# A change to a kernel

A Trainium2 kernel in raw Bass. Each change is traced through the code before it is run; then its result is given, and at the end why.

## The inputs

From the reference program:

~~~python
kernel_name = 'mk_adaln_d1_jaxref_r4_bb4f68'
~~~

The reference program's inputs, by name, type and shape:

~~~text
L0_attn_x: float32 [8, 2048, 256]
L0_attn_Wq: float32 [256, 1024]
L0_attn_Wk: float32 [256, 1024]
L0_attn_Wv: float32 [256, 1024]
L0_attn_Wo: float32 [1024, 256]
L0_attn_Wa: float32 [256, 16]
L0_attn_ba: float32 [16]
L0_ffn_gate_W: float32 [256, 8]
L0_ffn_gate_b: float32 [8]
L0_ffn_expert_W: float32 [8, 256, 256]
L0_ffn_expert_b: float32 [8, 256]
L0_c: float32 [8, 256]
L0_wmod: float32 [256, 1536]
~~~

## The kernel

This version passes the check below. Parts that the changes do not touch are left out, as marked.

~~~python
import concourse.bass as bass
from concourse import mybir
from contextlib import ExitStack
F32 = mybir.dt.float32
F32R = mybir.dt.float32r
ALU = mybir.AluOpType
ACT = mybir.ActivationFunctionType
AX_X = mybir.AxisListType.X
BATCH, SEQ, D = 8, 2048, 256
HEADS, DH = 16, 64
P_DIM = HEADS * DH
EXPERTS = 8
# ... lines 13 to 19 left out
CH = 128
NCH = 4
GT = CH * NCH
NG = BATCH * SEQ // GT
GPB = SEQ // GT
KT = D // 128
PAIRS = HEADS // 2
PT = P_DIM // 128
VW = DH + 1
LO = 32
ROWS = LO + HEADS
ROWS_A = 64
def after(eng, sem, count):
    if isinstance(count, int) and count <= 0:
        return
    eng.wait_ge(sem, count)
def exists(T):
    return not isinstance(T, int) or 0 <= T < NG
def unit(T, u, ahead):
    Tn, p = (T, u + ahead) if u + ahead < PAIRS else (T + 1, u + ahead - PAIRS)
    return Tn, p, Tn * PAIRS + p
# ... lines 41 to 50 left out
    for T in (-1, 0, 1):
# ... lines 52 to 57 left out
    for T in (NG - 2, NG - 1):
# ... lines 59 to 61 left out
def expert_groups(eng, group):
    group(-2, GPB - 2)
    group(-1, GPB - 1)
    for T in range(GPB):
        group(T, T)
    with eng.Fori(1, BATCH - 1) as b:
        for s in range(GPB):
            group(b * GPB + s, s)
    for T in range(NG - GPB, NG):
        group(T, T % GPB)
def adaln_block(nc, x, Wq, Wk, Wv, Wo, Wa, ba, gate_W, gate_b, expert_W, expert_b, c, wmod, out):
    tokens = x.rearrange("b (g c p) d -> (b g) p c d", p=CH, c=NCH)
    out_tokens = out.rearrange("b (g c p) d -> (b g) p c d", p=CH, c=NCH)
    x1_dram = nc.dram_tensor("x1_dram", [NG, CH, NCH, D], F32, kind="Internal").ap()
    gates_dram = nc.dram_tensor("gates_dram", [2, BATCH, D], F32, kind="Internal").ap()
    with ExitStack() as keep:
        mod = keep.enter_context(nc.sbuf_tensor("mod", [128, 4, KT, BATCH], F32))
        ident = keep.enter_context(nc.sbuf_tensor("ident", [128, 128], F32))
        bank = [keep.enter_context(nc.psum_tensor(f"bank{i}", [128, 512], F32)) for i in range(8)]
        attention_phase(nc, tokens, Wq, Wk, Wv, Wo, Wa, ba, c, wmod, x1_dram, gates_dram, mod, ident, bank)
        expert_phase(nc, x1_dram, gates_dram, gate_W, gate_b, expert_W, expert_b, out_tokens, mod, ident, bank)
def attention_phase(nc, tokens, Wq, Wk, Wv, Wo, Wa, ba, c, wmod, x1_dram, gates_dram, mod, ident, bank):
    with ExitStack() as ctx:
        def sb(name, shape, dt=F32):
            return ctx.enter_context(nc.sbuf_tensor(name, shape, dt))
        def sem(name):
            return ctx.enter_context(nc.semaphore(name))
# ... lines 89 to 91 left out
        wo_hi, wo_lo = (sb("wo_" + h, [128, PT, D], F32R) for h in ("hi", "lo"))
        wa = sb("wa", [128, KT, HEADS])
        ba2 = sb("ba2", [128, HEADS])
        ga = sb("ga", [128, BATCH, D])
        eye4 = sb("eye4", [128, NCH, CH])
        head_sel = sb("head_sel", [ROWS, HEADS, DH], F32R)
        head_sel32 = sb("head_sel32", [ROWS, HEADS])
        zero_row = sb("zero_row", [HEADS, CH])
# ... lines 100 to 104 left out
        x_res = sb("x_res", [128, NCH, D])
        xn = sb("xn", [128, NCH, D])
        stats = sb("stats", [128, NCH, 6])
        mean_var = sb("mean_var", [128, NCH, 2])
        var_eps = sb("var_eps", [128, NCH])
        rstd = sb("rstd", [128, NCH])
        h32 = sb("h32", [128, KT, GT])
        h_hi = [sb(f"h_hi{i}", [128, KT, GT], F32R) for i in range(2)]
        h_lo = [sb(f"h_lo{i}", [128, KT, GT], F32R) for i in range(2)]
        v_sb = sb("v_sb", [128, NCH, HEADS, VW])
        a_tok = sb("a_tok", [128, NCH, HEADS])
# ... lines 116 to 126 stand in the diff
        p_sb = sb("p_sb", [128, 2, 2, GT])
        kd_sb = sb("kd_sb", [128, NCH, 128])
        s_mid = sb("s_mid", [128, 2, NCH - 1, 2 * VW])
        carry = sb("carry", [128, 2, PAIRS, 2 * VW])
        den = sb("den", [128, 2, NCH])
        rden = sb("rden", [128, 2, NCH])
# ... lines 133 to 136 left out
        Q, K, SA, SB, KTR, NUM0, NUM1, DENSE = bank
        S = [SA, SB]
        U = [KTR[:, ch * 2 * VW:(ch + 1) * 2 * VW] for ch in range(NCH - 1)] + [NUM0[:, 0:2 * VW]]
        NUM = [NUM0, NUM1]
        wmod_loaded = sem("wmod_loaded"); small_loaded = sem("small_loaded"); w_loaded = [sem(f"w_loaded{i}") for i in range(5)]
        hi_split = sem("hi_split"); lo_split = sem("lo_split")
        consts_ready = sem("consts_ready"); carry_ready = sem("carry_ready"); ones_ready = sem("ones_ready"); fills = sem("fills")
        silu_e = sem("silu_e"); silu_step = sem("silu_step"); silu_ps = sem("silu_ps"); siluT_ready = sem("siluT_ready")
        mod_ps = sem("mod_ps"); mod_ready = sem("mod_ready"); gates_step = sem("gates_step")
        gates_stored = sem("gates_stored"); ga_loaded = sem("ga_loaded"); ba_ready = sem("ba_ready")
        x_loaded = sem("x_loaded"); res_loaded = sem("res_loaded"); x1_stored = sem("x1_stored")
        ln_step = sem("ln_step"); var_ready = sem("var_ready"); rstd_ready = sem("rstd_ready"); xn_ready = sem("xn_ready")
        hT_ps = sem("hT_ps"); h32_ready = sem("h32_ready"); h_hi_ready = sem("h_hi_ready"); h_lo_ready = sem("h_lo_ready")
        z_ps = sem("z_ps"); zb_ready = sem("zb_ready"); z_exp = sem("z_exp"); a_step = sem("a_step"); a_split = sem("a_split"); a_ready = sem("a_ready")
        arow_ps = sem("arow_ps"); az_ready = sem("az_ready")
        lam_step = sem("lam_step"); lam_hi_ready = sem("lam_hi_ready"); lam_ready = sem("lam_ready")
# ... lines 153 to 160 stand in the diff
        ktr_ps = sem("ktr_ps"); kd_ready = sem("kd_ready")
        u_ps = sem("u_ps"); state_step = sem("state_step"); entry_clamped = sem("entry_clamped")
        num_ps = sem("num_ps"); den_step = sem("den_step"); o_ready = sem("o_ready")
        oT_ps = sem("oT_ps"); oT_hi_ready = sem("oT_hi_ready"); oT_lo_ready = sem("oT_lo_ready")
        def wide(t, dims):
            return t.rearrange(f"p {dims} -> p ({dims})")
# ... lines 167 to 171 left out
        big_w = [(Wq, w_hi["wq"], w_lo["wq"], v_flat[:, 0:W]), (Wv, w_hi["wv"], w_lo["wv"], v_flat[:, W:2 * W]),
                 (Wk, w_hi["wk"], w_lo["wk"], p_flat[:, 0:W]),
                 (Wo[0:P_DIM // 2], wo_hi[:, 0:PT // 2, :], wo_lo[:, 0:PT // 2, :], wide(x_res[:, :, :], "c d")),
# ... lines 175 to 181 left out
        def _(sp):
# ... lines 183 to 186 left out
            for half in range(2):
                sp.dma_start(wmod_half[half], wm[:, :, half * 3 * D:(half + 1) * 3 * D]).then_inc(wmod_loaded, 16)
            sp.dma_start(x_in[:, :, :], tokens[0]).then_inc(x_loaded, 16)
            for n, (src, _, _, raw) in enumerate(big_w):
                if n == WK:
                    sp.wait_ge(mod_ps, 1)
                rows = src.rearrange("(k p) n -> p k n", p=128)
                sp.dma_start(raw.rearrange("p (k n) -> p k n", n=src.shape[1]), rows).then_inc(w_loaded[n], 16)
# ... lines 195 to 198 left out
            def step(T, s, u):
                if u == 0 and exists(T - 1):
                    after(sp, x1_ready, T * 2)
                    sp.dma_start(x1_dram[bass.ds(T - 1, 1)].rearrange("g p c d -> (g p) c d"), x_res[:, :, :])\
                      .then_inc(x1_stored, 16)
                if u == 0 and exists(T):
                    if isinstance(T, int) and T == 0:
                        sp.wait_ge(lo_split, WO0 + 1)
                    after(sp, x1_stored, T * 16)
                    sp.dma_start(x_res[:, :, :], tokens[bass.ds(T, 1)].rearrange("g p c d -> (g p) c d"))\
                      .then_inc(res_loaded, 16)
# ... lines 210 to 216 left out
        def _(pool):
# ... lines 218 to 230 left out
            pool.affine_select(out=eye4[:, :, :], in_=eye4[:, :, :], compare_op=ALU.not_equal, fill=1.0, base=0,
                               pattern=[[0, NCH], [-1, CH]], channel_multiplier=1).then_inc(consts_ready, 1)
            pool.affine_select(out=head_sel32[:, :], in_=head_sel32[:, :], compare_op=ALU.not_equal, fill=1.0,
                               base=0, pattern=[[-1, HEADS]], channel_multiplier=1).then_inc(fills, 1)
            pool.wait_ge(fills, 6)
            pool.affine_select(out=head_sel32[:, :], in_=head_sel32[:, :], compare_op=ALU.not_equal, fill=1.0,
                               base=-LO, pattern=[[-1, HEADS]], channel_multiplier=1).then_inc(consts_ready, 1)
            pool.wait_ge(mod_ps, 1)
            pool.memset(carry[:, :, :, :], 0.0).then_inc(carry_ready, 1)
            def h_low(T, s, kt):
# ... lines 241 to 261 stand in the diff
                    pool.wait_ge(lo_split, WV + 1)
# ... lines 263 to 269 stand in the diff
            act.wait_ge(small_loaded, 16 * SMALL)
            act.activation(c_e, c_sb, ACT.Exp, scale=-1.0).then_inc(silu_e, 1)
            def split_weight(n):
                _, hi, _, raw = big_w[n]
                act.wait_ge(w_loaded[n], 16)
                act.activation(wide(hi[:, :, :], "k n"), raw, ACT.Copy).then_inc(hi_split, 1)
            def v_out(T, half, ch):
                act.wait_ge(v_ps, T * 8 + half * NCH + ch + 1)
                hs = half * (HEADS // 2)
                act.activation(v_sb[:, ch, hs:hs + HEADS // 2, 0:DH],
                               DENSE[:, :].rearrange("p (h d) -> p h d", d=DH), ACT.Copy).then_inc(v_ready, 1)
            def h_out(T, s, kt):
# ... lines 282 to 290 left out
                act.activation(h_hi[s][:, kt, :], h32[:, kt, :], ACT.Copy).then_inc(h_hi_ready, 1)
            def dense_out(T, s, u, part):
# ... lines 293 to 297 left out
                if job == "a":
                    act.wait_ge(arow_ps, of + 1)
                    after(act, abc_ps, ((of - 1) * PAIRS + PAIRS - 1) * 2)
                    act.activation(az[so][:, :, :].rearrange("r c i -> r (c i)"), DENSE[0:ROWS, :], ACT.Copy)\
                       .then_inc(az_ready, 1)
            def step(T, s, u):
                Tb, _, b = unit(T, u, 1)
                Ta, _, a = unit(T, u, 2)
                if exists(Tb):
                    act.wait_ge(decay_ready, 2 * b + 2)
                    act.wait_ge(ktr_ps, b + 1)
                    for ch in range(NCH):
                        for hd in range(2):
                            ins = act.activation(kd_sb[:, ch, hd * DH:(hd + 1) * DH],
                                                 KTR[:, ch * CH + hd * DH:ch * CH + (hd + 1) * DH], ACT.Copy,
                                                 scale=decay[:, hd, (ch + 1) * CH - 1:(ch + 1) * CH])
                    ins.then_inc(kd_ready, 1)
                if exists(Ta):
# ... lines 316 to 327 stand in the diff
                    act.wait_ge(zb_ready, T + 2)
                    act.activation(a_tok[:, :, :], a_tok[:, :, :], ACT.Exp, scale=-1.0).then_inc(z_exp, 1)
                dense_out(T, s, u, 1)
                if isinstance(T, int) and T == -1:
                    for n in SPLIT_AT.get(u, ()):
                        split_weight(n)
                if exists(T):
                    n = T * PAIRS + u
                    act.wait_ge(oT_ps, n + 1)
# ... lines 337 to 343 stand in the diff
        def _(pe):
            pe.wait_ge(consts_ready, 8)
            pe.wait_ge(silu_step, 3)
            for kt in range(KT):
                mm = pe.transpose(DENSE[:, kt * BATCH:(kt + 1) * BATCH], c_e[:, kt * 128:(kt + 1) * 128],
                                  ident[0:BATCH, 0:BATCH])
# ... lines 350 to 373 left out
            def project(Tn, sn, p, w, dst, done):
# ... lines 375 to 378 left out
            def h_job(T, kt):
                after(pe, v_ready, (T - 1) * 8 + 7 + kt)
# ... lines 381 to 384 left out
                for ch in range(NCH):
                    mm = pe.transpose(DENSE[:, ch * CH:(ch + 1) * CH], xn[:, ch, kt * 128:(kt + 1) * 128], ident[:, :])
# ... lines 387 to 423 left out
            def wo_job(T, j):
                if j == 0:
                    after(pe, v_ready, T * 8 + (12 if exists(T + 1) else 8))
                    pe.wait_ge(oT_lo_ready, T * PAIRS + PAIRS)
                    if isinstance(T, int) and T == 0:
                        pe.wait_ge(lo_split, WO1 + 1)
                else:
                    pe.wait_ge(wo_scaled, T * 2 + 1)
# ... lines 432 to 449 left out
            def step(T, s, u):
                n = T * PAIRS + u
                Tb, pb, b = unit(T, u, 1)
                Ta, pa, a = unit(T, u, 2)
                sa = s if u + 2 < PAIRS else 1 - s
                if exists(Tb):
                    pe.wait_ge(q_ready, b + 1)
                    pe.wait_ge(k_ready, b + 1)
                    pe.wait_ge(decay_ready, 2 * b + 2)
                    for ch in range(NCH):
                        tok = slice(ch * CH, (ch + 1) * CH)
                        for hd in range(2):
                            rows = slice(hd * DH, (hd + 1) * DH)
# ... lines 463 to 465 left out
                    after(pe, state_step, b * 8 - 2)
                    for ch in range(NCH):
                        mm = pe.transpose(KTR[:, ch * CH:(ch + 1) * CH], k_sb[:, ch * CH:(ch + 1) * CH], ident[:, :])
                    mm.then_inc(ktr_ps, 1)
                if exists(Ta):
                    pe.wait_ge(h_lo_ready, Ta * 2 + 2)
                    if isinstance(Ta, int) and a == 0:
                        pe.wait_ge(lo_split, WK + 1)
                    after(pe, qs_ready, a)
                    project(Ta, sa, pa, "wq", Q, q_ps)
                dense_job(T, s, u, 0)
                if exists(Ta):
                    pe.wait_ge(az_ready, Ta + 1)
                    after(pe, p_ready, 2 * a)
                    for hd in range(2):
                        hcol = head_sel[:, 2 * pa + hd, 0:1]
                        pe.matmul(S[hd][:, :], hcol.to_broadcast([ROWS, 128]),
                                  az[sa][:, :, :].rearrange("r c i -> r (c i)"),
                                  start=True, stop=True).then_inc(abc_ps, 1)
                    after(pe, oT_lo_ready, a - 2)
                    project(Ta, sa, pa, "wk", K, k_ps)
                def states(chunks):
                    for ch in chunks:
                        mm = pe.matmul(U[ch], kd_sb[:, ch, :], v_sb[:, ch, 2 * pb:2 * pb + 2, :], start=True, stop=True)
                    mm.then_inc(u_ps, 1)
                if exists(Tb):
                    pe.wait_ge(kd_ready, b + 1)
                    if isinstance(Tb, int) and b == 0:
                        pe.wait_ge(ones_ready, 1)
                    pe.wait_ge(v_ready, Tb * 8 + (NCH if pb < PAIRS // 2 else 2 * NCH))
                    states(range(NCH - 1))
                if exists(T):
# ... lines 498 to 500 left out
                    after(pe, o_ready, 2 * n)
                    for ch in range(NCH):
                        tok = slice(ch * CH, (ch + 1) * CH)
                        state = carry[:, s, u, :] if ch == 0 else s_mid[:, u % 2, ch - 1, :]
                        at = (ch % 2) * 2 * VW
                        num = NUM[ch // 2]
                        pe.matmul(num[:, at:at + 2 * VW], qs_sb[:, u % 2, tok], state, start=True, stop=False)
                        for hd in range(2):
                            mm = pe.matmul(num[:, at + hd * VW:at + (hd + 1) * VW], p_sb[:, u % 2, hd, tok],
                                           v_sb[:, ch, 2 * u + hd, :], start=False, stop=(hd == 1))
                        if ch % 2:
# ... lines 512 to 520 stand in the diff
                    for ch in (2 * half, 2 * half + 1):
                        mm = pe.transpose(K[:, ch * CH:(ch + 1) * CH], o_sb[:, ch, :], ident[:, :])
# ... lines 523 to 529 stand in the diff
                    states(range(NCH - 1, NCH))
                if exists(T):
                    transpose_o(1).then_inc(oT_ps, 1)
            attention_steps(pe, step)
        @block.vector
        def _(dve):
            dve.wait_ge(silu_e, 1)
            dve.tensor_scalar(c_e, c_e, 1.0, None, ALU.add).then_inc(silu_step, 1)
            dve.wait_ge(silu_step, 1)
            dve.reciprocal(c_e, c_e).then_inc(silu_step, 1)
            dve.wait_ge(silu_step, 2)
            dve.tensor_tensor(c_e, c_e, c_sb, ALU.mult).then_inc(silu_step, 1)
            dve.tensor_scalar(ba2[:, :], ba2[:, :], DECAY_BIAS_SHIFT, None, ALU.add).then_inc(ba_ready, 1)
            dve.wait_ge(silu_ps, 1)
            dve.tensor_copy(silu_t[:, :, :], DENSE[:, 0:KT * BATCH].rearrange("p (k b) -> p k b", b=BATCH))\
# ... lines 545 to 551 stand in the diff
            for m in range(MOD_A):
                dve.tensor_scalar(mod[:, m, :, :], mods[:, m, :, :], float(m % 2), None, ALU.add)\
                   .then_inc(mod_ready, 1)
            g_ps = SB[0:BATCH, :].rearrange("b (s d) -> b s d", s=2)
            dve.tensor_scalar(gates_sign, g_ps, 0.0, 2.0, ALU.is_ge, ALU.mult).then_inc(gates_step, 1)
            dve.tensor_scalar(gates, g_ps, -1.0, None, ALU.mult).then_inc(gates_step, 1)
# ... lines 558 to 560 left out
            dve.scalar_tensor_tensor(gates, gates_sign, -1.0, gates, ALU.add, ALU.mult).then_inc(gates_step, 1)
            def split_weight(n):
                _, hi, lo, raw = big_w[n]
                dve.wait_ge(hi_split, n + 1)
                dve.tensor_tensor(wide(lo[:, :, :], "k n"), raw, wide(hi[:, :, :], "k n").bitcast(F32), ALU.subtract)\
                   .then_inc(lo_split, 1)
            def wo_out(T, s, j):
# ... lines 568 to 571 left out
                after(dve, x1_ready, T * 2)
                gb = ga[:, bass.ds(b, 1), :].to_broadcast([128, 2, D])
                dve.tensor_tensor(xn[:, 2 * j:2 * j + 2, :], DENSE[:, :].rearrange("p (c d) -> p c d", d=D), gb,
                                  ALU.mult).then_inc(wo_scaled, 1)
            def ln_stats(T):
                dve.wait_ge(x_loaded, T * 16 + 16)
                for ch in range(NCH):
                    dve.bn_stats(stats[:, ch, :], x_in[:, ch, :]).then_inc(ln_step, 1)
                dve.wait_ge(ln_step, T * 8 + NCH)
                dve.sem_inc(stats_seen)
                for ch in range(NCH):
                    dve.bn_aggr(mean_var[:, ch, :], stats[:, ch, :]).then_inc(ln_step, 1)
                dve.wait_ge(ln_step, T * 8 + 8)
                dve.tensor_scalar(var_eps[:, :].unsqueeze(2), mean_var[:, :, 1:2], LN_EPS, None, ALU.add)\
                   .then_inc(var_ready, 1)
            def ln_apply(T):
                dve.wait_ge(rstd_ready, T + 1)
                after(dve, x1_ready, T * 2 - 2)
                for ch in range(NCH):
                    ins = dve.tensor_scalar(xn[:, ch, :], x_in[:, ch, :], mean_var[:, ch, 0:1], rstd[:, ch:ch + 1],
                                            ALU.subtract, ALU.mult)
                ins.then_inc(xn_ready, 1)
            def z_out(T):
                dve.wait_ge(z_ps, T + 1)
                dve.wait_ge(ba_ready, 1)
                dve.tensor_tensor(a_tok[:, :, :], DENSE[:, 0:NCH * HEADS].rearrange("p (c h) -> p c h", h=HEADS),
                                  ba2[:, :].unsqueeze(1).to_broadcast([128, NCH, HEADS]), ALU.add).then_inc(zb_ready, 1)
            def sigmoid(T):
                dve.wait_ge(z_exp, T + 1)
                dve.tensor_scalar(a_tok[:, :, :], a_tok[:, :, :], 1.0, None, ALU.add).then_inc(a_step, 1)
                after(dve, arow_ps, T)
                dve.wait_ge(a_step, T * 3 + 1)
                a, hi, lo = (a_cols[:, :, at:at + HEADS] for at in (ROWS_A, 0, LO))
                dve.reciprocal(a.bitcast(F32), a_tok[:, :, :]).then_inc(a_step, 1)
                dve.wait_ge(a_step, T * 3 + 2)
                dve.tensor_copy(hi, a.bitcast(F32)).then_inc(a_step, 1)
                dve.wait_ge(a_step, T * 3 + 3)
                dve.tensor_tensor(lo, a.bitcast(F32), hi.bitcast(F32), ALU.subtract).then_inc(a_split, 1)
                dve.wait_ge(a_split, T + 1)
                dve.memset(a_cols[0:1, :, 0:ROWS].bitcast(F32), 0.0).then_inc(a_ready, 1)
            def decay_products(T):
                dve.wait_ge(arow_ps, T + 1)
                after(dve, lam_ready, T)
                for ch in range(NCH):
                    tok = slice(ch * CH, (ch + 1) * CH)
                    dve.tensor_tensor_scan(lam_row[:, tok], DENSE[ROWS_A:ROWS_A + HEADS, tok], zero_row[:, :], 1.0,
                                           ALU.mult, ALU.add).then_inc(lam_step, 1)
# ... lines 619 to 626 left out
            def chain(Tb, sb_, pb, b, ch, hd):
                entry = carry[:, sb_, pb, :]
                nb = pb % 2
                if ch == 0 and hd == 0:
                    if sb_ == 0 and not (isinstance(Tb, int) and Tb == 0):
                        i = Tb >> 1
                        dve.wait_ge(state_step, (b - PAIRS + 1) * 8)
                        dve.tensor_scalar(entry, entry, bound[:, bass.ds(i, 1)], neg_bound[:, bass.ds(i, 1)],
                                          ALU.min, ALU.max).then_inc(entry_clamped, 1)
                        dve.wait_ge(entry_clamped, Tb * (PAIRS // 2) - PAIRS + pb + 1)
                    if isinstance(Tb, int) and b == 0:
                        dve.wait_ge(carry_ready, 1)
                    dve.wait_ge(lam_end_ready, b + 1)
                    dve.wait_ge(u_ps, 2 * b + 1)
                if ch == NCH - 1 and hd == 0:
                    dve.wait_ge(u_ps, 2 * b + 2)
                src = entry if ch == 0 else s_mid[:, nb, ch - 1, :]
                dst = s_mid[:, nb, ch, :] if ch < NCH - 1 else carry[:, 1 - sb_, pb, :]
                rows = slice(hd * DH, (hd + 1) * DH)
                cols = slice(hd * VW, (hd + 1) * VW)
                if ch:
                    dve.wait_ge(state_step, b * 8 + ch * 2 + hd - 1)
                dve.scalar_tensor_tensor(dst[rows, cols], src[rows, cols], lam_end[rows, nb, ch:ch + 1], U[ch][rows, cols],
                                         ALU.mult, ALU.add).then_inc(state_step, 1)
            def step(T, s, u):
                n = T * PAIRS + u
                Tb, pb, b = unit(T, u, 1)
                Ta, pa, a = unit(T, u, 2)
                nb = (u + 1) % 2
                na = u % 2
                sb_ = s if u + 1 < PAIRS else 1 - s
                if exists(Tb):
                    for hd in range(2):
                        dve.wait_ge(s_ps, 2 * b + hd + 1)
                        dve.wait_ge(decay_ready, 2 * b + hd + 1)
                        dve.tensor_tensor(p_sb[:, nb, hd, :], S[hd][:, :], decay[:, hd, :], ALU.mult)\
# ... lines 663 to 671 stand in the diff
                if exists(Ta):
                    after(dve, kd_ready, a)
                    for hd in range(2):
# ... lines 675 to 705 stand in the diff
                    dve.wait_ge(lam_ps, a + 1)
                    dve.tensor_copy(lam_end[:, na, :].unsqueeze(2),
                                    Q[:, :].rearrange("p (c i) -> p c i", i=CH)[:, :, CH - 1:CH]).then_inc(lam_end_ready, 1)
                    dve.wait_ge(q_ready, a + 1)
                    if isinstance(Ta, int) and a == 0:
                        dve.wait_ge(lo_split, WO1 + 1)
                    dve.tensor_tensor(qs_sb[:, na, :], Q[:, :], q_sb[:, :], ALU.mult).then_inc(qs_ready, 1)
                dense_out(T, s, u, 1)
                if exists(Tb):
                    for hd in range(2):
                        chain(Tb, sb_, pb, b, NCH - 1, hd)
# ... lines 717 to 719 left out
                if exists(T):
                    dve.wait_ge(oT_hi_ready, n + 1)
                    dve.tensor_tensor(oT_lo[:, u, :], K[:, :], oT_hi[:, u, :].bitcast(F32), ALU.subtract)\
                       .then_inc(oT_lo_ready, 1)
            attention_steps(dve, step)
def expert_phase(nc, x1_dram, gates_dram, gate_W, gate_b, expert_W, expert_b, out_tokens, mod, ident, bank):
    EW = EXPERTS * D
    EB = 512 // D
    BLOCKS = 2 * EXPERTS // EB
    EB_ROWS = 2 * LO + EXPERTS
    BLOCK_ADDS = 2 * EB
    with ExitStack() as ctx:
        def sb(name, shape, dt=F32):
            return ctx.enter_context(nc.sbuf_tensor(name, shape, dt))
        def sem(name):
            return ctx.enter_context(nc.semaphore(name))
        ew_hi, ew_lo = (sb("ew_" + h, [128, KT, EXPERTS, D], F32R) for h in ("hi", "lo"))
# ... lines 737 to 744 left out
        x1 = [sb(f"x1_{i}", [128, NCH, D]) for i in range(GPB)]
        xn = sb("xn2", [128, NCH, D])
        stats = sb("stats2", [128, NCH, 6])
# ... lines 748 to 750 left out
        h32 = sb("h32_2", [128, KT, GT])
        h_hi = [sb(f"h2_hi{i}", [128, KT, GT], F32R) for i in range(2)]
        h_lo = [sb(f"h2_lo{i}", [128, KT, GT], F32R) for i in range(2)]
        sc, p, first, second, tmp = (sb(n, [128, NCH, EXPERTS]) for n in ("sc", "prob", "first", "second", "tmp"))
# ... lines 755 to 761 left out
        loaded = sem("e_loaded"); ew_loaded = [sem(f"ew_loaded{i}") for i in range(EXPERTS // EB)]; gb_loaded = sem("gb_loaded"); hi_split = sem("e_hi_split"); lo_split = sem("e_lo_split")
        fills = sem("e_fills")
        x1_loaded = [sem(f"x1_loaded{i}") for i in range(GPB)]
        out_stored = [sem(f"out_stored{i}") for i in range(GPB)]
        ln_step = sem("ln2_step"); var_ready = sem("var2_ready"); rstd_ready = sem("rstd2_ready"); xn_ready = sem("xn2_ready")
        hT_ps = sem("h2T_ps"); h32_ready = sem("h2_32_ready"); h_hi_ready = sem("h2_hi_ready"); h_lo_ready = sem("h2_lo_ready")
        stats_seen = sem("stats2_seen"); sums_seen = sem("sums_seen")
        gate_ps = sem("gate_ps"); route_step = sem("route_step"); route_exp_in = sem("route_exp_in"); route_exp = sem("route_exp"); total_ready = sem("total_ready")
        comb_ready = sem("comb_ready"); combT_ps = sem("combT_ps"); combT_ready = sem("combT_ready")
        comb_hi = sem("comb_hi"); comb_zero = sem("comb_zero"); comb_split = sem("comb_split")
        bias_ps = sem("bias_ps"); acc_ready = sem("acc_ready"); eb_hi = sem("eb_hi"); eb_ready = sem("eb_ready")
        y_ps = sem("y_ps"); y_added = sem("y_added"); scaled = sem("scaled"); result_ready = sem("result_ready")
        ROUTE = 20
        ROUTE_BLOCK = 3
        ADDS = BLOCKS * BLOCK_ADDS
# ... lines 777 to 780 left out
        def _(sp):
            def load(T, s):
                after(sp, out_stored[s], (T - s) * (16 // GPB))
                sp.dma_start(x1[s][:, :, :], x1_dram[bass.ds(T, 1)].rearrange("g p c d -> (g p) c d"))\
                  .then_inc(x1_loaded[s], 16)
            load(0, 0)
            sp.wait_ge(fills, 2 + EXPERTS)
            for at in (0, LO, 2 * LO):
                sp.dma_start(eb_raw[at:at + EXPERTS, :], expert_b).then_inc(loaded, 16)
# ... lines 790 to 796 left out
            def store(T, s):
                sp.wait_ge(result_ready, T * 2 + 2)
                sp.dma_start(out_tokens[bass.ds(T, 1)].rearrange("g p c d -> (g p) c d"), x1[s][:, :, :])\
                  .then_inc(out_stored[s], 16)
            def group(T, s):
                if exists(T - 1):
                    store(T - 1, (s - 1) % GPB)
                if exists(T + 3) and not (isinstance(T, int) and T + 3 < 2):
                    load(T + 3, (s + 3) % GPB)
            expert_groups(sp, group)
            store(NG - 1, (NG - 1) % GPB)
            for s in range(GPB):
                sp.wait_ge(out_stored[s], 16 * NG // GPB)
        @block.gpsimd
        def _(pool):
# ... lines 812 to 816 left out
            def result(T, s, pair):
                b = batch_row(T)
                if isinstance(T, int) and T == 0:
                    pool.wait_ge(gb_loaded, 16)
                pool.wait_ge(y_added, T * ADDS + (pair + 1) * (ADDS // 2))
                pool.sem_inc(sums_seen)
                a = acc[s % 2][:, 2 * pair:2 * pair + 2, :]
                rows = x1[s][:, 2 * pair:2 * pair + 2, :]
                pool.tensor_tensor(a, a, gb[:, bass.ds(b, 1), :].to_broadcast([128, 2, D]), ALU.mult).then_inc(scaled, 1)
# ... lines 826 to 836 stand in the diff
        def _(act):
            act.wait_ge(loaded, 16 * 5)
            act.activation(eb[:, :], eb_raw[:, :], ACT.Copy).then_inc(eb_hi, 1)
            def group(T, s):
                if exists(T):
                    for j in range(2):
                        act.wait_ge(bias_ps, T * 2 + j + 1)
                        after(act, result_ready, (T - 2) * 2 + j + 1)
                        act.activation(acc[s % 2][:, 2 * j:2 * j + 2, :], BIAS[j][:, :].rearrange("p (c d) -> p c d", d=D),
                                       ACT.Copy).then_inc(acc_ready, 1)
                if not exists(T + 1):
                    return
                Tn, sn = T + 1, (s + 1) % 2
                b = batch_row(Tn)
                after(act, h_lo_ready, Tn * 2)
                after(act, gate_ps, Tn)
                for kt in range(KT):
                    act.wait_ge(hT_ps, Tn * 2 + kt + 1)
                    act.activation(h32[:, kt, :], HT[:, :], ACT.Identity, bias=mod[:, 2, kt, bass.ds(b, 1)],
                                   scale=mod[:, 3, kt, bass.ds(b, 1)]).then_inc(h32_ready, 1)
                    act.wait_ge(h32_ready, Tn * 2 + kt + 1)
                    act.activation(h_hi[sn][:, kt, :], h32[:, kt, :], ACT.Copy).then_inc(h_hi_ready, 1)
                act.wait_ge(route_exp_in, Tn + 1)
                act.activation(p[:, :, :], sc[:, :, :], ACT.Exp).then_inc(route_exp, 1)
                if isinstance(T, int) and T == -1:
                    for q in range(EXPERTS // EB):
                        act.wait_ge(ew_loaded[q], 16 * EB)
                        act.activation(piece(ew_hi, q), piece(ew_raw, q), ACT.Copy).then_inc(hi_split, 1)
                act.wait_ge(combT_ps, Tn + 1)
                after(act, bias_ps, Tn * 2)
                act.activation(combT[:, :], GATE[0:EB_ROWS, :], ACT.Copy).then_inc(combT_ready, 1)
            expert_groups(act, group)
        @block.tensor
        def _(pe):
            pe.wait_ge(loaded, 16 * 5)
            def y_block(T, s, j):
# ... lines 873 to 877 left out
                for i in range(2):
                    y = Y[2 * (j % 2) + i]
                    tok = slice((2 * pair + i) * CH, (2 * pair + i + 1) * CH)
                    after(pe, y_added, T * ADDS + (j - 1) * BLOCK_ADDS - 1 + i)
# ... lines 882 to 886 left out
            def transpose_h(Tn, kt):
                pe.wait_ge(xn_ready, Tn + 1)
# ... lines 889 to 892 left out
            def gate(Tn):
                pe.wait_ge(h32_ready, Tn * 2 + 2)
# ... lines 895 to 900 left out
            def transpose_comb(Tn):
                pe.wait_ge(comb_split, Tn * 2 + 2)
# ... lines 903 to 905 left out
            def biases(T):
# ... lines 907 to 909 left out
                after(pe, acc_ready, T * 2)
                for j in range(2):
                    for i in range(2):
                        ch = 2 * j + i
                        mm = pe.matmul(BIAS[j][:, i * D:(i + 1) * D], combT[:, ch * CH:(ch + 1) * CH], eb[:, :],
# ... lines 915 to 932 left out
        def _(dve):
            dve.wait_ge(fills, 2 + EXPERTS)
            dve.wait_ge(loaded, 16 * 5)
            lo_rows = slice(2 * LO, EB_ROWS)
# ... lines 937 to 940 left out
            def add(T, s, m):
                j, k = m // BLOCK_ADDS, m % BLOCK_ADDS
# ... lines 943 to 946 left out
                a = acc[s % 2][:, 2 * pair + i, :]
                if e == 0:
                    dve.wait_ge(acc_ready, T * 2 + pair + 1)
                else:
                    dve.wait_ge(y_added, T * ADDS + m - 1)
# ... lines 952 to 961 stand in the diff
                for ch in range(NCH):
                    dve.bn_aggr(mean_var[:, ch, :], stats[:, ch, :]).then_inc(ln_step, 1)
                dve.wait_ge(ln_step, Tn * 8 + 8)
                dve.tensor_scalar(var_eps[:, :].unsqueeze(2), mean_var[:, :, 1:2], LN_EPS, None, ALU.add)\
                   .then_inc(var_ready, 1)
            def ln_apply(Tn, xs):
                dve.wait_ge(rstd_ready, Tn + 1)
                after(dve, hT_ps, Tn * 2)
                for ch in range(NCH):
                    ins = dve.tensor_scalar(xn[:, ch, :], x1[xs][:, ch, :], mean_var[:, ch, 0:1], rstd[:, ch:ch + 1],
                                            ALU.subtract, ALU.mult)
                ins.then_inc(xn_ready, 1)
            def h_low(Tn, sn):
                for kt in range(KT):
                    dve.wait_ge(h_hi_ready, Tn * 2 + kt + 1)
                    dve.tensor_tensor(h_lo[sn][:, kt, :], h32[:, kt, :], h_hi[sn][:, kt, :].bitcast(F32), ALU.subtract)\
                       .then_inc(h_lo_ready, 1)
            def route(Tn, sn, between):
                count = [0]
                def counted(ins):
# ... lines 982 to 984 left out
                    dve.wait_ge(route_step, Tn * ROUTE + count[0])
# ... lines 986 to 988 left out
                s_, p_, f1, f2, t_ = (t[:, :, :] for t in (sc, p, first, second, tmp))
                dve.wait_ge(gate_ps, Tn + 1)
                counted(dve.tensor_tensor(s_, GATE[:, 0:NCH * EXPERTS].rearrange("p (c e) -> p c e", e=EXPERTS),
                                          gbias[:, :].unsqueeze(1).to_broadcast([128, NCH, EXPERTS]), ALU.add))
# ... lines 993 to 995 left out
                dve.wait_ge(route_exp, Tn + 1)
                counted(dve.tensor_reduce(red[:, 1, :], p_, AX_X, ALU.add))
# ... lines 998 to 1004 left out
                counted(dve.scalar_tensor_tensor(t_, f1, -2.0, p_, ALU.mult, ALU.add))
# ... lines 1006 to 1010 left out
                counted(dve.tensor_tensor(f1, f1, f2, ALU.add))
                counted(dve.scalar_tensor_tensor(t_, p_, W_THRES, f1, ALU.max, ALU.mult))
                counted(dve.tensor_reduce(red[:, 7, :], t_, AX_X, ALU.add))
                assert count[0] == ROUTE
                dve.reciprocal(red[:, 0, :], red[:, 7, :]).then_inc(total_ready, 1)
                dve.wait_ge(total_ready, Tn + 1)
                dve.scalar_tensor_tensor(comb[sn][:, :, :], t_, 1.0 / TOP_K, per_expert(red[:, 0, :]), ALU.mult, ALU.mult)\
                   .then_inc(comb_ready, 1)
                cols = [comb_cols[:, :, at:at + EXPERTS] for at in (0, LO, 2 * LO)]
                dve.wait_ge(comb_zero, 1)
                after(dve, combT_ps, Tn)
                dve.wait_ge(comb_ready, Tn + 1)
                dve.tensor_copy(cols[0], comb[sn][:, :, :]).then_inc(comb_hi, 1)
                dve.tensor_copy(cols[2], comb[sn][:, :, :]).then_inc(comb_split, 1)
                dve.wait_ge(comb_hi, Tn + 1)
                dve.tensor_tensor(cols[1], comb[sn][:, :, :], cols[0].bitcast(F32), ALU.subtract).then_inc(comb_split, 1)
            def group(T, s):
                def adds(m0, m1):
                    if exists(T):
                        for m in range(m0, m1):
                            add(T, s, m)
                if exists(T + 1):
                    ln_apply(T + 1, (s + 1) % GPB)
                adds(0, 2 * BLOCK_ADDS)
# ... lines 1035 to 1051 stand in the diff
                        dve.tensor_tensor(piece(ew_lo, q), piece(ew_raw, q), piece(ew_hi, q).bitcast(F32), ALU.subtract)\
                           .then_inc(lo_split, 1)
            expert_groups(dve, group)
_INS = ["L0_attn_x", "L0_attn_Wq", "L0_attn_Wk", "L0_attn_Wv", "L0_attn_Wo", "L0_attn_Wa", "L0_attn_ba",
        "L0_ffn_gate_W", "L0_ffn_gate_b", "L0_ffn_expert_W", "L0_ffn_expert_b", "L0_c", "L0_wmod"]
_OUTS = [((BATCH, SEQ, D), "float32")]
# ... lines 1058 to 1075 left out
~~~

## The check

Each version is built for the chip and then run in the instruction-level simulator with its race detector on. The run must end, and the outputs must be finite and agree with the reference within bounds. A version can fail by a data race, a semaphore race, a deadlock, NaN or inf, wrong values, a read of memory that it has not written, or a refusal by the build. The simulator fills memory that was never written with NaN and refuses most reads of bytes that still belong to an earlier tile.

## Change 1, to the kernel above

~~~diff
--- before.py
+++ after.py
@@ -116,11 +116,12 @@
         a_cols = sb("a_cols", [128, NCH, ROWS_A + HEADS], F32R)
         lam_row = sb("lam_row", [HEADS, GT])
         az = [sb(f"az{i}", [ROWS, NCH, CH], F32R) for i in range(2)]
-        lam = [sb(f"lam{i}", [ROWS, NCH, CH], F32R) for i in range(2)]
+        lam = sb("lam", [ROWS, NCH, CH], F32R)
         oT_hi = sb("oT_hi", [128, PT, GT], F32R)
         oT_lo = sb("oT_lo", [128, PT, GT], F32R)
         q_sb = sb("q_sb", [128, GT])
         k_sb = sb("k_sb", [128, GT])
+        positive = sb("positive", [128, GT])
         qs_sb = sb("qs_sb", [128, 2, GT])
         lam_end = sb("lam_end", [128, 2, NCH])
         decay = sb("decay", [128, 2, GT])
@@ -153,8 +154,8 @@
         v_ps = sem("v_ps"); v_ready = sem("v_ready")
         wo_ps = sem("wo_ps"); wo_scaled = sem("wo_scaled"); x1_ready = sem("x1_ready")
         stats_seen = sem("stats_seen")
-        q_ps = sem("q_ps"); q_exp = sem("q_exp"); q_neg = sem("q_neg"); q_ready = sem("q_ready")
-        k_ps = sem("k_ps"); k_exp = sem("k_exp"); k_neg = sem("k_neg"); k_ready = sem("k_ready")
+        q_ps = sem("q_ps"); q_exp = sem("q_exp"); q_neg = sem("q_neg"); q_pos = sem("q_pos"); q_ready = sem("q_ready")
+        k_ps = sem("k_ps"); k_exp = sem("k_exp"); k_neg = sem("k_neg"); k_pos = sem("k_pos"); k_ready = sem("k_ready")
         abc_ps = sem("abc_ps"); decay_ready = sem("decay_ready")
         lam_ps = sem("lam_ps"); qs_ready = sem("qs_ready"); lam_end_ready = sem("lam_end_ready")
         s_ps = sem("s_ps"); p_ready = sem("p_ready")
@@ -241,21 +242,31 @@
                 pool.wait_ge(h_hi_ready, T * 2 + kt + 1)
                 pool.tensor_tensor(h_lo[s][:, kt, :], h32[:, kt, :], h_hi[s][:, kt, :].bitcast(F32), ALU.subtract)\
                     .then_inc(h_lo_ready, 1)
-            def lam_low(T, s):
+            def lam_low(T):
                 pool.wait_ge(lam_hi_ready, T + 1)
-                hi, lo = (lam[s][at:at + HEADS, :, :].rearrange("r c i -> r (c i)") for at in (0, LO))
+                hi, lo = (lam[at:at + HEADS, :, :].rearrange("r c i -> r (c i)") for at in (0, LO))
                 pool.tensor_tensor(lo, lam_row[:, :], hi.bitcast(F32), ALU.subtract).then_inc(lam_ready, 1)
+            def add_residual(T, j):
+                if j == 0:
+                    pool.wait_ge(res_loaded, (T + 1) * 16)
+                pool.wait_ge(wo_scaled, T * 2 + j + 1)
+                rows = x_res[:, 2 * j:2 * j + 2, :]
+                pool.tensor_tensor(rows, rows, xn[:, 2 * j:2 * j + 2, :], ALU.add).then_inc(x1_ready, 1)
             def step(T, s, u):
+                Ta, _, a = unit(T, u, 2)
+                if exists(Ta):
+                    pool.wait_ge(q_exp, a + 1)
+                    pool.tensor_tensor(q_sb[:, :], positive[:, :], q_sb[:, :], ALU.add).then_inc(q_ready, 1)
                 if u == 0 and exists(T + 1):
                     after(pool, var_ready, T + 2)
                     pool.tensor_tensor(rstd[:, :], var_eps[:, :], half_neg[:, :], ALU.pow).then_inc(rstd_ready, 1)
                 if u == 0 and exists(T - 1):
-                    for j in range(2):
-                        if j == 0:
-                            pool.wait_ge(res_loaded, T * 16)
-                        pool.wait_ge(wo_scaled, (T - 1) * 2 + j + 1)
-                        rows = x_res[:, 2 * j:2 * j + 2, :]
-                        pool.tensor_tensor(rows, rows, xn[:, 2 * j:2 * j + 2, :], ALU.add).then_inc(x1_ready, 1)
+                    add_residual(T - 1, 0)
+                if exists(Ta):
+                    pool.wait_ge(k_exp, a + 1)
+                    pool.tensor_tensor(k_sb[:, :], positive[:, :], k_sb[:, :], ALU.add).then_inc(k_ready, 1)
+                if u == 0 and exists(T - 1):
+                    add_residual(T - 1, 1)
                 if u in (2, 3) and exists(T + 1):
                     h_low(T + 1, 1 - s, u - 2)
                 if isinstance(T, int) and T == -1 and u == 4:
@@ -263,7 +274,8 @@
                     pool.memset(v_sb[:, :, :, DH:VW], 1.0).then_inc(ones_ready, 1)
                     pool.wait_ge(ones_ready, 1)
                 if u == 5 and exists(T + 1):
-                    lam_low(T + 1, 1 - s)
+                    lam_low(T + 1)
+                    pool.wait_ge(lam_ready, T + 2)
             attention_steps(pool, step)
         @block.scalar
         def _(act):
@@ -316,12 +328,16 @@
                     act.wait_ge(q_ps, a + 1)
                     after(act, qs_ready, a)
                     act.activation(q_sb[:, :], Q[:, :], ACT.Relu, scale=-1.0).then_inc(q_neg, 1)
+                    after(act, k_ready, a)
+                    act.activation(positive[:, :], Q[:, :], ACT.Relu).then_inc(q_pos, 1)
                     act.wait_ge(q_neg, a + 1)
                     act.activation(q_sb[:, :], q_sb[:, :], ACT.Exp, scale=-1.0).then_inc(q_exp, 1)
                 dense_out(T, s, u, 0)
                 if exists(Ta):
                     act.wait_ge(k_ps, a + 1)
                     act.activation(k_sb[:, :], K[:, :], ACT.Relu, scale=-1.0).then_inc(k_neg, 1)
+                    act.wait_ge(q_ready, a + 1)
+                    act.activation(positive[:, :], K[:, :], ACT.Relu).then_inc(k_pos, 1)
                     act.wait_ge(k_neg, a + 1)
                     act.activation(k_sb[:, :], k_sb[:, :], ACT.Exp, scale=-1.0).then_inc(k_exp, 1)
                 if u == 4 and exists(T + 1):
@@ -337,7 +353,8 @@
                     act.activation(oT_hi[:, u, :], K[:, :], ACT.Copy).then_inc(oT_hi_ready, 1)
                 if u == 5 and exists(T + 1):
                     act.wait_ge(lam_step, (T + 2) * NCH)
-                    act.activation(lam[1 - s][0:HEADS, :, :].rearrange("r c i -> r (c i)"), lam_row[:, :], ACT.Copy)\
+                    after(act, lam_ps, (T + 1) * PAIRS)
+                    act.activation(lam[0:HEADS, :, :].rearrange("r c i -> r (c i)"), lam_row[:, :], ACT.Copy)\
                        .then_inc(lam_hi_ready, 1)
             attention_steps(act, step)
         @block.tensor
@@ -512,9 +529,9 @@
                             mm.then_inc(num_ps, 1)
                 if exists(Ta):
                     pe.wait_ge(lam_ready, Ta + 1)
-                    pe.wait_ge(q_ready, a + 1)
+                    pe.wait_ge(q_pos, a + 1)
                     pe.matmul(Q[:, :], head_sel[:, 2 * pa:2 * pa + 2, :].rearrange("r h d -> r (h d)"),
-                              lam[sa][:, :, :].rearrange("r c i -> r (c i)"), start=True, stop=True).then_inc(lam_ps, 1)
+                              lam[:, :, :].rearrange("r c i -> r (c i)"), start=True, stop=True).then_inc(lam_ps, 1)
                 dense_job(T, s, u, 1)
                 def transpose_o(half):
                     pe.wait_ge(o_ready, 2 * n + half + 1)
@@ -523,7 +540,7 @@
                     return mm
                 if exists(T):
                     if exists(Ta):
-                        pe.wait_ge(k_ready, a + 1)
+                        pe.wait_ge(k_pos, a + 1)
                     transpose_o(0)
                 if exists(Tb):
                     after(pe, o_ready, 2 * b - 1)
@@ -545,7 +562,7 @@
                .then_inc(siluT_ready, 1)
             dve.wait_ge(consts_ready, 8)
             dve.tensor_copy(head_sel[:, :, :], head_sel32[:, :].unsqueeze(2).to_broadcast([ROWS, HEADS, DH]))
-            for t in (*lam, a_cols):
+            for t in (lam, a_cols):
                 dve.memset(t[:, :, :].bitcast(F32), 0.0)
             dve.wait_ge(mod_ps, 1)
             mods = SA[:, 0:MOD_A * KT * BATCH].rearrange("p (m k b) -> p m k b", k=KT, b=BATCH)
@@ -663,9 +680,6 @@
                            .then_inc(p_ready, 1)
                 if u == 2 and exists(T + 1):
                     ln_apply(T + 1)
-                if exists(Ta):
-                    dve.wait_ge(q_exp, a + 1)
-                    dve.scalar_tensor_tensor(q_sb[:, :], Q[:, :], 1.0, q_sb[:, :], ALU.add, ALU.max).then_inc(q_ready, 1)
                 if u == 0 and exists(T + 1):
                     ln_stats(T + 1)
                 dense_out(T, s, u, 0)
@@ -675,31 +689,22 @@
                         dve.wait_ge(abc_ps, 2 * a + hd + 1)
                         dve.tensor_tensor_scan(decay[:, hd, :], S[hd][:, :], eye4[:, :, :].rearrange("p c i -> p (c i)"),
                                                0.0, ALU.mult, ALU.add).then_inc(decay_ready, 1)
-                    dve.wait_ge(k_exp, a + 1)
-                    dve.scalar_tensor_tensor(k_sb[:, :], K[:, :], 1.0, k_sb[:, :], ALU.add, ALU.max).then_inc(k_ready, 1)
                 if exists(T):
                     for half in range(2):
                         dve.wait_ge(num_ps, 2 * n + half + 1)
                         num = NUM[half][:, 0:4 * VW].rearrange("p (e v) -> p e v", v=VW)
                         dve.tensor_scalar(den[:, half, :].unsqueeze(2), num[:, :, DH:VW], DEN_EPS, None, ALU.add)\
                            .then_inc(den_step, 1)
-                        if exists(Tb):
-                            chain(Tb, sb_, pb, b, half, 0)
                         dve.wait_ge(den_step, 4 * n + 2 * half + 1)
                         dve.reciprocal(rden[:, half, :], den[:, half, :]).then_inc(den_step, 1)
-                        if exists(Tb):
-                            chain(Tb, sb_, pb, b, half, 1)
                         dve.wait_ge(den_step, 4 * n + 2 * half + 2)
                         dve.tensor_tensor(o_sb[:, 2 * half:2 * half + 2, :].rearrange("p c (h d) -> p (c h) d", d=DH),
                                           num[:, :, 0:DH], rden[:, half, :].unsqueeze(2).to_broadcast([128, 4, DH]),
                                           ALU.mult).then_inc(o_ready, 1)
-                elif exists(Tb):
-                    for ch in range(2):
+                if exists(Tb):
+                    for ch in range(NCH - 1):
                         for hd in range(2):
                             chain(Tb, sb_, pb, b, ch, hd)
-                if exists(Tb):
-                    for hd in range(2):
-                        chain(Tb, sb_, pb, b, 2, hd)
                 if u == 4 and exists(T + 1):
                     sigmoid(T + 1)
                 if exists(Ta):
@@ -826,11 +831,12 @@
                 pool.wait_ge(scaled, T * 2 + pair + 1)
                 pool.tensor_tensor(rows, rows, a, ALU.add).then_inc(result_ready, 1)
             def group(T, s):
+                if exists(T):
+                    result(T, s, 0)
                 if exists(T + 2):
                     pool.wait_ge(var_ready, T + 3)
                     pool.tensor_tensor(rstd[:, :], var_eps[:, :], half_neg2[:, :], ALU.pow).then_inc(rstd_ready, 1)
                 if exists(T):
-                    result(T, s, 0)
                     result(T, s, 1)
             expert_groups(pool, group)
         @block.scalar
@@ -952,10 +958,11 @@
                 y = Y[2 * (j % 2) + i]
                 dve.scalar_tensor_tensor(a, y[:, (k // 2) * D:(k // 2 + 1) * D], comb[s % 2][:, 2 * pair + i, e:e + 1], a,
                                          ALU.mult, ALU.add).then_inc(y_added, 1)
-            def ln_stats(Tn, xs):
-                dve.wait_ge(x1_loaded[xs], (Tn - xs) * (16 // GPB) + 16)
-                for ch in range(NCH):
-                    dve.bn_stats(stats[:, ch, :], x1[xs][:, ch, :]).then_inc(ln_step, 1)
+            def ln_stats(Tn, xs, ch):
+                if ch == 0:
+                    dve.wait_ge(x1_loaded[xs], (Tn - xs) * (16 // GPB) + 16)
+                dve.bn_stats(stats[:, ch, :], x1[xs][:, ch, :]).then_inc(ln_step, 1)
+            def ln_variance(Tn):
                 after(dve, xn_ready, Tn)
                 dve.wait_ge(ln_step, Tn * 8 + NCH)
                 dve.sem_inc(stats_seen)
@@ -1035,17 +1042,23 @@
                 if exists(T + 1):
                     h_low(T + 1, (s + 1) % 2)
                 adds(2 * BLOCK_ADDS, ROUTE_BLOCK * BLOCK_ADDS)
-                if exists(T + 2):
-                    ln_stats(T + 2, (s + 2) % GPB)
                 first = ROUTE_BLOCK * BLOCK_ADDS
                 def between(k):
                     if exists(T) and k % 2 == 0:
                         add(T, s, first + k // 2 - 1)
+                    if exists(T + 2) and k % 2 and k // 2 < NCH:
+                        ln_stats(T + 2, (s + 2) % GPB, k // 2)
                 if exists(T + 1):
                     route(T + 1, (s + 1) % 2, between)
-                    adds(first + ROUTE // 2, ADDS)
+                    adds(first + ROUTE // 2, ADDS - BLOCK_ADDS)
                 else:
-                    adds(first, ADDS)
+                    adds(first, ADDS - BLOCK_ADDS)
+                    if exists(T + 2):
+                        for ch in range(NCH):
+                            ln_stats(T + 2, (s + 2) % GPB, ch)
+                if exists(T + 2):
+                    ln_variance(T + 2)
+                adds(ADDS - BLOCK_ADDS, ADDS)
                 if isinstance(T, int) and T == -1:
                     for q in range(EXPERTS // EB):
                         dve.wait_ge(hi_split, q + 1)
~~~

### Trace

1. The hunks in order.
- `lam` goes from two slots to one tile; a new F32 tile `positive` [128, 512] appears.
- New semaphores `q_pos` and `k_pos`.
- Pool: `lam_low` uses the single `lam`; `add_residual` is split in two; new adds `q_sb = positive + q_sb` and `k_sb = positive + k_sb` now raise `q_ready` and `k_ready`; a wait on `lam_ready` follows `lam_low`.
- ACT: `Relu` of banks Q and K into `positive`; a wait on `lam_ps` precedes the `lam` write.
- PE: the `lam` matmul into Q waits on `q_pos`, `transpose_o(0)` into K waits on `k_pos`.
- DVE: memset of the single `lam`; two `scalar_tensor_tensor` blocks removed with their waits on `q_exp` and `k_exp`; the `chain` calls move behind the `den` loop.
- Expert Pool: `result(T, s, 0)` moves before the `rstd` pow.
- Expert DVE: `ln_stats` is split into per-chunk `bn_stats` and `ln_variance`, both moved.

2. Values, legality, space. Old: `max(Q + 1, exp(-relu(-Q)))`. New: `relu(Q) + exp(-relu(-Q))`. For Q ≥ 0 both give Q + 1; for Q < 0 both give exp(Q). The Pool adds touch only SBUF F32 tiles, so the ban on PSUM for GpSimd is kept. SBUF gains 2 KiB with `positive` and loses 2 KiB with one `lam`.

3. Does anything order ACT's write of `positive` before Pool's read? ACT issues, for unit a:
`Relu(-Q) -> q_sb .then_inc(q_neg)`, `Relu(Q) -> positive .then_inc(q_pos)`, `act.wait_ge(q_neg, a + 1)`, `Exp(q_sb) .then_inc(q_exp)`.
Pool runs `pool.wait_ge(q_exp, a + 1)` and then reads `positive`. It never waits on `q_pos`. The increment of `q_exp` belongs to the Exp, which waited only on `q_neg`, raised by the instruction before the `positive` write. For a = 0: `q_neg` = 1 releases the Exp, `q_exp` = 1 releases Pool, and no one on that path needed `q_pos` = 1. The only waiter on `q_pos` is PE, ahead of the `lam` matmul, and Pool's add does not follow it. The Trainium skill, in "PSUM — Partial Sum Buffer", calls the ScalarE queue strict FIFO and states completion in program order for matmuls; for ACTIVATEs it does not say that a later increment covers an earlier write. "ScalarE: Activation LUTs" states that back-to-back ACTIVATEs overlap. The write and the read are linked by issue order on ACT alone, in every unit from a = 0 to a = 255.

4. The K side has the same shape: `Relu(K) -> positive .then_inc(k_pos)`, `wait_ge(k_neg, a + 1)`, Exp with `k_exp`, and Pool waits on `k_exp` only. The link is again issue order.

5. Overwrites of `positive`. The K write stands behind `act.wait_ge(q_ready, a + 1)`, the completion of Pool's q add. The Q write of unit a stands behind `after(act, k_ready, a)`, the k add of unit a − 1. Both write-after-read pairs close. ACT's `k_sb` write of unit a against PE's reads of unit a − 1: it waits on `k_ps` a + 1, raised by `project(... "wk", K, k_ps)`, issued after those matmuls and transposes in the same PE step, so PE order closes it.

6. Banks Q and K. `q_pos` a + 1 is raised by the last ACT read of Q. The earlier read, `Relu(-Q)`, raises `q_neg`, which PE does not wait on before overwriting Q with the `lam` matmul. The old `q_ready` covered it through `q_exp`. The same holds for K, `k_neg` and `transpose_o(0)`. These two pairs now also rest on ACT issue order. DVE's later Q reads wait on `lam_ps` a + 1, which follows `q_pos`.

7. The single `lam`. At u = 5 of group T ACT writes rows 0:16 for T + 1 after `lam_ps` ≥ (T + 1)·8. In step (T, 5), a = 8T + 7, whose matmul raises `lam_ps` to 8T + 8, the last reader of group T. For T = −1 the count is 0 and the wait is skipped. At (T, 6), a = 8(T + 1) and PE waits on `lam_ready` ≥ T + 2. Pool's lo rows follow `lam_hi_ready`, hence the same `lam_ps`. Can this hang? PE's matmul at (T, 5) needs `lam_ready` T + 1, already met, and `q_pos` a + 1, issued early in ACT's same step. No cycle forms. The DVE memset of `lam` precedes `lam_step` increments on DVE that come many semaphore-waited instructions later.

8. Cycles through Pool. Step (T, u): q add needs `q_exp` a + 1, which needs `q_ps` a + 1 and `qs_ready` a, both available from the previous step. ACT then waits on `q_ready` a + 1 before `Relu(K)`. At u = 0 Pool waits between the two adds on `var_ready` T + 2 and `wo_scaled` 2T − 1. `ln_stats(T + 1)` on DVE at u = 0 needs `x_loaded` only, and `wo_out(T − 1, s, 0)` does not need `k_ready` of this step in the printed lines. The dispatch in `dense_out` and `dense_job` is left out. `add_residual(T − 1, 1)` needs `wo_scaled` 2T, and `wo_job` j = 1 needs `wo_scaled` 2T − 1; it stands after the k add, so `k_ready` is not held by it. No cycle appears in the printed lines.

9. Removed DVE waits. `q_exp` ordered DVE behind ACT's early step, which includes `kd_ready` b + 1; the scan keeps `after(dve, kd_ready, a)` with a = b + 1. `qs_sb` keeps `dve.wait_ge(q_ready, a + 1)`. The chain order stays ch 0, 1, 2, then 3, with counts `b * 8 + ch * 2 + hd - 1` unchanged. `U[3]` in NUM0 is written after `o_ready` 2b − 1 = 2n + 1, which no longer sits behind a chain. The `s_mid` slot `pb % 2` differs from the slot `u % 2` that PE reads.

10. Expert phase. `ROUTE` = 20, so odd k = 1, 3, 5, 7 give chunks 0 to 3; the caller of `between` is partly left out. For T = −2 the else branch issues all four. `ln_step` keeps 8 per group. `bn_stats` for Tn overwrites `stats` after `wait_ge(ln_step, Tn * 8)` of the previous group. ADDS = 32: `result(T, s, 0)` needs `y_added` 32T + 16, reached before `ln_variance` at add 28; pair 1 needs 32T + 32, and the last four adds need nothing from Pool. The pow overwrites `rstd` after `var_ready` T + 3, which follows `after(dve, xn_ready, Tn)`. This part closes.

11. Weighing. Values, space and counts hold, and no hang shows in the printed lines. The first open pair is ACT's write of `positive` against Pool's read at a = 0, where `q_pos` is not on Pool's path; the pairs of steps 4 and 6 follow. The kernel's own waits such as `act.wait_ge(q_neg, a + 1)` treat ACT order as insufficient for data. The doubt is whether the detector counts an engine's increment as covering its earlier instructions; `kd_ready` is raised by the last of eight ACT writes in the passing code, which points that way. That pattern has the identical structure: earlier ACT writes read by PE behind one later increment, run under the same detector. It makes a report on steps 3, 4 and 6 unlikely, though it does not prove order on the chip. The forecast is a pass, with the read of `positive` as the riskiest access, held by `pool.wait_ge(q_exp, a + 1)` on the increment of a later ACT instruction.

Verdict before the run: it passes the check (chance of passing: 66 in 100).

### Result

The version failed with a data race.

~~~text
RaceCondition: Serialization hazard (Pool instruction with Q7 core 2 writing SBUF partitions 32-47 then Pool instruction with Q7 core 0 writing SBUF partitions 32-47): the earlier instruction is Pool instruction #44 and engine Pool is only synchronized with Pool instructions through #43 when the current instruction issues; two Q7 cores both reading, or both writing, the same 16 SBUF partitions at the same time can corrupt data and hang the Pool engine (seen on trn2 hardware). Make the Pool engine wait for the earlier instruction's completion before it issues the current one.
Earlier instruction:
I-225 :  PL TensorTensor wait:S[k_exp]>=8 out=[dt.float32@k_sb_set:[[512, 128], [1, 512]]] in=[dt.float32@positive_set:[[512, 128], [1, 512]], dt.float32@k_sb_set:[[512, 128], [1, 512]]] op=AluOpType.add  update:S[k_ready]++1
Current instruction:
I-227 :  PL TensorTensor wait:S[lam_hi_ready]>=2 out=[dt.float32r@lam_set+16384:[[512, 16], [1, 512]]] in=[dt.float32@lam_row_set:[[512, 16], [1, 512]], dt.float32@lam_set:[[512, 16], [1, 512]]] op=AluOpType.subtract  update:S[lam_ready]++1
~~~

## Trying a fix

The message pairs two Pool instructions at T = 0, u = 5. The earlier, #44, is the new k add: `k_exp` >= 8 gives a = 7, and its output `k_sb` covers 128 partitions from partition 0, so Q7 core 2 writes 32-47. The current one is `lam_low(1)`: `lam_hi_ready` >= 2, output `lam` rows 32 to 47. Cores are counted from the operand's start partition, so core 0 writes those. The new add set this off: nothing makes Pool wait for `k_ready` 8 before `lam_low`. A repair can supply that completion. The change's wait on `lam_ready` covers only the opposite order. A wait beside `lam_low` suffices, since no other printed Pool instruction in these steps starts above partition 0. At T = -1 the count a + 1 is 0, so `after` rightly skips it.

~~~diff
--- before.py
+++ after.py
@@ -275,4 +275,5 @@
                     pool.wait_ge(ones_ready, 1)
                 if u == 5 and exists(T + 1):
+                    after(pool, k_ready, a + 1)
                     lam_low(T + 1)
                     pool.wait_ge(lam_ready, T + 2)
~~~

Pool now waits for `k_ready` 8T + 8 before writing `lam` rows 32 to 47, so #44 is complete and core 0 cannot meet core 2. The increment comes from the add just issued, which depends on nothing later on Pool, so the wait adds no cycle. The next increment of `k_ready` is issued after the wait. The remaining risk is a fault that this one hid, in the split residual add, the loop's counts or the expert phase; a pass is likelier. Chance of passing: 83 in 100.

The patched version passed the check.

The run confirms that waiting for `k_ready` a + 1 removes the reported overlap and that no fault hidden behind it fails the check; the patched version was not run on a chip. The patch cures the fault and keeps all of the change. It gives up only the overlap of the k add with `lam_low` at `u == 5`. The wait could also stand directly after the k add, where without a condition it would bind in every step.

## Why change 1 failed

Two Q7 cores must not both read, or both write, the same 16 partitions at once, even where the tensors share no bytes: that rule comes from the message. The Trainium skill, in "GPSIMD Engine Reference", states that consecutive Pool instructions are no barrier between cores. In the passing kernel Pool issued nothing else at `u == 5`; its last work before `lam_low` was `h_low` at `u == 3`, likely ordered through the ACT and PE waits, and at T = -1 the memset at `u == 4`, which `pool.wait_ge(ones_ready, 1)` completes.

The trace in hindsight. No step checked the new adds against their Pool neighbours for cores that write the same partitions; step 8 followed Pool's order for hangs alone. Step 2 checked only that "The Pool adds touch only SBUF F32 tiles", and step 7 rested on "Pool's lo rows follow `lam_hi_ready`, hence the same `lam_ps`", which covers PE's reads of `lam` and not the add issued just before. The new `pool.wait_ge(lam_ready, T + 2)` guarded only the far side of `lam_low`, a cue that step 1 listed and no step examined.

The suspicions of steps 3, 4 and 6 stand unchanged in the patched version, so the detector did not report them; that settles nothing about the chip. Step 11's forecast of a pass, with the read of `positive` as the riskiest access, was wrong, since the fault lay between two Pool instructions that it did not weigh.

The counts in steps 3, 7, 9 and 10 recount correctly. Step 8 was wrong that `q_ps` a + 1 is available from the previous step: PE issues `project(Ta, sa, pa, "wq", Q, q_ps)` for that unit in the same step, which has no bearing on this fault.

To carry over. When a change adds or moves GpSimd instructions, compare each with the Pool instructions before and after it. Where different Q7 cores, counted from each operand's start partition, would both write or both read the same 16 partitions, check that some wait makes the earlier instruction complete before the later one issues, even where the tensors differ.
